# A change to a kernel

A Trainium2 kernel in Tile. Each change is traced through the code before it is run; then its result is given, and at the end why.

## The inputs

From the reference program:

~~~python
kernel_name = 'mk_conv_attn_hybrid_d4_conv_nchw96_3f3673'
~~~

The reference program's inputs, by name, type and shape:

~~~text
x: float32 [4, 96, 64, 64]
L0_conv_Win: float32 [192, 96]
L0_conv_conv_w: float32 [192, 1, 3, 3]
L0_conv_conv_b: float32 [192]
L0_conv_sel_w: float32 [4, 38, 192]
L0_conv_dt_w: float32 [4, 192, 6]
L0_conv_dt_b: float32 [4, 192]
L0_conv_A_logs: float32 [768, 16]
L0_conv_Ds: float32 [768]
L0_conv_ln_g: float32 [192]
L0_conv_ln_b: float32 [192]
L0_conv_Wout: float32 [96, 192]
L1_conv_w1: float32 [576, 96]
L1_conv_g1: float32 [576]
L1_conv_b1: float32 [576]
L1_conv_m1: float32 [576]
L1_conv_v1: float32 [576]
L1_conv_wd: float32 [576, 1, 3, 3]
L1_conv_gd: float32 [576]
L1_conv_bd: float32 [576]
L1_conv_md: float32 [576]
L1_conv_vd: float32 [576]
L1_conv_w2: float32 [96, 576]
L1_conv_g2: float32 [96]
L1_conv_b2: float32 [96]
L1_conv_m2: float32 [96]
L1_conv_v2: float32 [96]
L2_attn_w1: float32 [192, 96]
L2_attn_bn1_gamma: float32 [192]
L2_attn_bn1_beta: float32 [192]
L2_attn_bn1_mean: float32 [192]
L2_attn_bn1_var: float32 [192]
L2_attn_r: float32 [192, 192]
L2_attn_i: float32 [192, 192]
L2_attn_rb: float32 [192]
L2_attn_ib: float32 [192]
L2_attn_w2: float32 [96, 192]
L2_attn_bn2_gamma: float32 [96]
L2_attn_bn2_beta: float32 [96]
L2_attn_bn2_mean: float32 [96]
L2_attn_bn2_var: float32 [96]
L2_ffn_W1: float32 [384, 96]
L2_ffn_b1: float32 [384]
L2_ffn_W2: float32 [96, 384]
L2_ffn_b2: float32 [96]
L3_attn_Wqkv: float32 [96, 288]
L3_attn_bqkv: float32 [288]
L3_attn_Wff: float32 [96, 96]
L3_attn_bff: float32 [96]
L3_ffn_W1: float32 [384, 96]
L3_ffn_b1: float32 [384]
L3_ffn_W2: float32 [96, 384]
L3_ffn_b2: float32 [96]
~~~

## The kernel

This version passes the check below. Parts that the changes do not touch are left out, as marked.

~~~python
from contextlib import ExitStack, nullcontext
from itertools import chain
import numpy as np
import concourse.bass as bass
import concourse.tile as tile
from concourse import mybir
from concourse._compat import with_exitstack
F32 = mybir.dt.float32
F16 = mybir.dt.float16
F8 = mybir.dt.float8e5
AF = mybir.ActivationFunctionType
ALU = mybir.AluOpType
AX = mybir.AxisListType
PSUM = bass.MemoryType.PSUM
B, C, H, W = 4, 96, 64, 64
L = H * W
K, NS, R, DI = 4, 16, 6, 192
NE = R + 2 * NS
HID, NT1 = 576, 5
FF = 4 * C
CH = 512
NCH = L // CH
RPC = CH // W
NTOK = L // 128
NI, NJ = DI // 32, NS // 4
ROWB = 256
# ... lines 27 to 32 stand in the diff
WORK = {"weights": 47.0, "turn": 70.0, "front": 417.0, "conv": 447.0,
        "spectral": 111.2, "layer_2": 231.0, "product": 1.2, "layer_3": 153.6, "layer_3_turn": 223.6}
RATE = 6.0
SHARE = {"pe": (3.0, 3.2), "act": (2.4, 2.8), "dve": (1.5, 2.0)}
NQ, NG, NPAIR = 4, HID // 32, H // 2
COLS = [
    ("convb_a", 1), ("convb_b", 1), ("ds_a", 4), ("ds_b", 4), ("one", 1),
    ("lng_a", 1), ("lng_b", 1), ("lnb_a", 1), ("lnb_b", 1),
    ("gd", 5), ("bd", 5), ("md", 5), ("vd", 5),
# ... lines 42 to 51 left out
CST = [
    ("ident", 128), ("two", 128), ("cen_a", ROWB), ("cen_b", ROWB), ("stack", 32), ("diag", 32), ("grp", C), ("mean_a", C), ("mean_b", C),
    ("cen", 128), ("mean", 128), ("r1", 128), ("r2", 128), ("mask", C),
]
def _offsets(fields):
    at, out = 0, {}
# ... lines 58 to 66 left out
def hybrid_kernel(ctx: ExitStack, tc: tile.TileContext, a: dict):
    pe, ac, dv = ((lambda us, banks=0, ind=False, e=e: (e, us, banks, ind)) for e in ("pe", "act", "dve"))
    wait = lambda n: ("wait", n, 0, False)
    nc = tc.nc
    mm = nc.tensor.matmul
    act = nc.scalar.activation
    load = nc.sync.dma_start
    store = nc.sync.dma_start
    pool = lambda name, bufs=1, **kw: ctx.enter_context(tc.tile_pool(name=name, bufs=bufs, **kw))
# ... lines 76 to 78 left out
    dram2 = pool("dram2", bufs=2, space=bass.MemoryType.DRAM)
    BANKS = {"mm": 3, "da": 4, "y": 1}
    alone = []
    def turns(of):
        of.append(of.pop(0))
        return of[-1]
    def bank(tag="mm", turn=True):
        if alone and tag == "mm" and turn:
            tag = turns(alone)
        if tag == "mm":
            held_banks[0] += 1
        return psum.tile([128, CH], F32, name=f"ps_{tag}", tag=tag, bufs=BANKS[tag])
# ... lines 91 to 101 left out
        at = COL[name].start + i
        return cols[rows, at : at + 1]
    def load_row(out, name):
        load(out, a["rows"][:, ROW[name]].partition_broadcast(out.shape[0]))
        return out
    def rsqrt(out, var):
        act(out, var, AF.Ln, bias=eps[: out.shape[0]])
        act(out, out, AF.Exp, scale=-0.5)
    def batch_norm(s, t, g, b, m, v):
        yield ac(0.4)
        rsqrt(s, v)
        yield dv(0.3)
# ... lines 114 to 139 stand in the diff
        for i in range(sets):
            t = dram1.tile(shape, F32, name=f"{name}{i}")
            if zero is not None:
                zero(t)
            out.append(t)
        return out
    d_delta = [images(f"delta{k}_", [NCH, DI, CH], sets=3) for k in range(K)]
    d_du = [images(f"du{k}_", [NCH, DI, CH], sets=3) for k in range(K)]
    d_bc = [images(f"bc{k}_", [NCH, 2 * NS, CH], sets=3) for k in range(K)]
    d_y = [images(f"y{k}_", [NCH, 256, CH]) for k in range(K)]
    d_yt = images("yt_", [NCH, DI, CH])
    d_skip = images("skip_", [NCH, DI, CH], sets=B)
    d_x1 = images("x1_", [128, H + 2, W + 2], lambda t: store(t, a["padded"]))
    d_x2, d_half, d_x4 = (images(n, [C, L]) for n in ("x2_", "half_", "x4_"))
    def chunk(c):
        return slice(c * CH, (c + 1) * CH)
    def split(t):
        return t.rearrange("p (a b) -> p a b", a=RPC)
    def view(t, o, c):
        if o == 0:
            return split(t[:, chunk(c)])
# ... lines 161 to 175 left out
    wa2 = small.tile([128, 2, C], F32, name="wa2")
# ... lines 177 to 180 left out
    rib = small.tile([128, DI], F32, name="rib")
# ... lines 182 to 185 left out
    ffn = [(small.tile([128, FF], F8, name=f"w1q{n}"), small.tile([128, 3, C], F8, name=f"w2q{n}"),
            small.tile([128, 4], F32, name=f"bq{n}")) for n in range(2)]
    def scratch(t):
        at = 0
        def take(parts, *shape):
            nonlocal at
            n = int(np.prod(shape))
            at += n
            out = t[:parts, at - n : at]
            return out if len(shape) == 1 else out.rearrange("p (a b) -> p a b", b=shape[1])
        return take
    def first_weights():
        take = scratch(big("weights"))
        win = take(128, DI)
        load(win, a["win_t"])
        load_row(taps.rearrange("p t d -> p (t d)"), "convw")
        load(sel, a["sel"])
        load(dtw, a["dtw"])
        load(cst[:, : CS["grp"].start], a["cst"][:, : CS["grp"].start])
        load(cst[:, CS["grp"].stop :], a["cst"][:, CS["grp"].stop :])
# ... lines 206 to 208 left out
        load(pre, a["pre"])
# ... lines 210 to 216 left out
    def later_weights():
        for t, n in ((w1, "w1_t"), (w2, "w2_t"), (wkv, "wkv"), (wq, "wq_t"), (wff, "wff"), (wa2, "wa2_t")):
            load(t, a[n])
        take = scratch(big("weights"))
        wo_a, wo_b = take(128, C), take(64, C)
        load(wo_a, a["wout_t"][0:128])
        load(wo_b, a["wout_t"][128:DI])
# ... lines 224 to 231 left out
        yield dv(0.8)
# ... lines 233 to 236 left out
        for wc, lo in ((wc_a, 0), (wc_b, 128)):
# ... lines 238 to 241 left out
            yield dv(0.3)
            nc.vector.tensor_copy(wc, p[:, :C])
            free()
        yield ac(1.6)
        rsqrt(s1, v1)
        yield ac(0.4)
        rsqrt(v2r, v2r)
        yield dv(0.9)
        nc.vector.tensor_mul(s1, s1, g1)
        yield dv(0.9)
        nc.vector.tensor_mul(t1, m1, s1)
        yield dv(0.9)
        nc.vector.tensor_sub(t1, b1, t1)
        yield dv(1.1)
        nc.vector.tensor_mul(w1[:C], w1[:C], s1[:C])
        nc.vector.tensor_copy(w1[C : C + 1], t1[C : C + 1])
        yield dv(1.1)
# ... lines 259 to 272 left out
        for at in (0, 1):
# ... lines 274 to 277 left out
        for part in range(3):
# ... lines 279 to 303 left out
        for at in (0, 1):
# ... lines 305 to 313 left out
        for n, (w1f, w2f), (wq1, wq2, bq) in zip(("f2", "f3"), floats, ffn):
# ... lines 315 to 323 left out
    def later(out, t, then=None):
        to_store.append((out, t, then))
# ... lines 326 to 331 left out
    def ahead(n, first, items):
        items, got = list(items), []
        for i, item in enumerate(items):
            while len(got) < min(i + 1 + n, len(items)):
                got.append(first(items[len(got)]))
            yield item, got[i]
    def in_turn(items, make, matmuls, take, evict, depth=2, ready=None):
        made = []
        def oldest():
            p, item, at = made.pop(0)
            yield take[:3] + (at,)
            evict(p, item)
            free()
        items, n = iter(items), 0
        while True:
            while ready is not None and not ready(n):
                yield wait(1)
            item = next(items, None)
            if item is None:
                break
            yield make[:3] + (n > 0,)
            p = bank()
            matmuls(p, item)
            made.append((p, item, clock[0]))
            n += 1
            if len(made) == depth:
                yield from oldest()
        while made:
            yield from oldest()
# ... lines 361 to 403 left out
    def input_conv(b, u, c, there, done):
# ... lines 405 to 425 left out
        for e in (0, 1):
            for dup in (0, 64):
                yield ac(0.6)
                act(ub[dup : dup + 64, chunk(c + e)], p[64 * e : 64 * e + 64], AF.Identity,
                    bias=col("convb_b", rows=slice(64 * e, 64 * e + 64)))
        free()
        yield ac(4.8)
        with tc.high_priority():
            cs = slice(c * CH, (c + 2) * CH)
            act(ua[:, cs], ua[:, cs], AF.Silu)
            last = act(ub[:, cs], ub[:, cs], AF.Silu)
# ... lines 437 to 442 left out
    def scan_inputs(b, u, o, c, done):
# ... lines 444 to 451 left out
        mm(p, lhsT=sel[:, o, 0, :], rhs=view(ua, o, c), start=True, stop=False)
        mm(p, lhsT=sel[:, o, 1, :], rhs=view(ub, o, c), start=False, stop=True)
        yield ac(0.7)
        xd = tmp("xd")
        act(xd, p, AF.Identity, bias=col("one"))
# ... lines 457 to 459 left out
        for part in range(3):
# ... lines 461 to 477 left out
            nc.vector.scalar_tensor_tensor(p, p, 0.0, z, ALU.max, ALU.add)
            yield dv(0.85)
            g = tmp("g")
            nc.vector.tensor_mul(split(g), split(p), view(ub if part == 2 else ua, o, c))
            for rows, k, ch in at:
                later(d_du[k][i][c][ch], g[rows])
            yield ac(0.6)
            nc.scalar.copy(z, p)
            free(behind=True)
            for rows, k, ch in at:
                later(d_delta[k][i][c][ch], z[rows])
        traced[b].add((o, c))
    def turn(b):
        im = b % 2
        early = b == B - 1
        while scanned[b] < (2 if early else 3) * NCH:
            yield wait(1)
        parts = [big("ya"), big("yb")]
        for lo in (128, 0) if early else (0, 128):
            for t, k in zip(parts, (1, 3)):
                load(t[:, :L].rearrange("p (c l) -> p c l", c=NCH),
                     d_y[k][im][:, lo : lo + 128, :].rearrange("c p l -> p c l"))
            rows = not (early and lo == 128)
            def fetch(c):
                y, u = (t[:, L + c % 4 * CH : L + c % 4 * CH + CH] for t in parts)
                if rows:
                    load(y, d_y[0][im][c, lo : lo + 128])
                load(u[: min(128, DI - lo)], d_skip[b][c, lo : min(lo + 128, DI)])
                return y, u
            whole = lo == 0
            m, add = (128, const("ident")) if whole else (64, const("two")[:, :64])
            skip = skips[:, 0] if whole else skips[:64, 1, :64]
            def added(p, of):
                c, (y, u) = of
                p = p[:m]
                for n, t in enumerate(parts):
                    rhs = t[:, :L].rearrange("p (w h) -> p h w", h=H)[:, c * RPC : (c + 1) * RPC, :]
                    mm(split(p), lhsT=add, rhs=rhs, start=n == 0, stop=False)
                if rows:
                    mm(p, lhsT=add, rhs=y, start=False, stop=False)
                mm(p, lhsT=skip, rhs=u[: skip.shape[0]], start=False, stop=True)
            def stored(p, of):
                s = tmp("yrow")[:m]
                nc.scalar.copy(s, p[:m])
                later(d_yt[im][of[0]][lo : lo + m], s)
            chunks = ahead(1, fetch, range(NCH))
            ready = (lambda n: scanned[b] >= 2 * NCH + min(n + 2, NCH)) if early and rows else (lambda n: True)
            yield wait(10)
            yield from in_turn(chunks, pe(3.8, 1), added, ac(0.6), stored, ready=ready)
            yield wait(2)
    def scan_outputs(b, done):
        there = lambda c: scanned[b] >= 4 * NCH - c
        def fetch(c):
            out = []
            yt, y0, y2 = (of[b % 2][c] for of in (d_yt, d_y[0], d_y[2]))
            for part in (yt[:128], y2[:128], yt[128:], y2[128:]) + ((y0[128:],) if b == B - 1 else ()):
                s = arrival("ypart")
                load(s[: part.shape[0]], part)
                out.append(s[: part.shape[0]])
            return out
        coming = None
        for c in reversed(range(NCH)):
            while not there(c):
                yield wait(1)
            if coming is None:
                coming = fetch(c)
                yield wait(3)
            parts, coming = coming, None
            y = []
            for name, of in (("ident", parts[:2]), ("two", parts[2:])):
                yield pe(1.8, 1, name == "two")
                p = bank()
                for n, s in enumerate(of):
                    mm(p, lhsT=const(name, slice(0, s.shape[0])), rhs=s, start=n == 0, stop=n == len(of) - 1)
                yield ac(0.6)
                y.append(tmp("yrow"))
                nc.scalar.copy(y[-1], p)
                free()
            x = tmp("xc")
            load(x[:C], a["x"][b][:, chunk(c)])
            if c > 0 and there(c - 1):
                coming = fetch(c - 1)
            yield from output_norm(b, c, x, y)
            yield wait(1)
            done.add(c)
    def output_norm(b, c, x, y):
        im = b % 2
        q = []
        for lo in (0, 128):
# ... lines 567 to 570 left out
            yield ac(0.7)
            s = tmp("sq")
            act(s, p, AF.Square)
            free()
            q.append(s)
# ... lines 576 to 579 left out
        yield ac(1.3)
# ... lines 581 to 587 left out
        yield dv(0.7)
        nc.vector.tensor_mul(po[:C], r[:C], po[:C])
        yield dv(0.75)
        nc.vector.scalar_tensor_tensor(x[:C], po[:C], wout_bias, x[:C], ALU.add, ALU.add)
        free()
        later(d_x1[im][:C, 1 + c * RPC : 1 + (c + 1) * RPC, 1 : W + 1], split(x[:C]))
    def conv_block(b):
        im = b % 2
        held = {"read": 0}
# ... lines 597 to 602 stand in the diff
            held["ring"] = ring
            at = [(held["h"], 8 * 8 * (W + 2) + n * CH) for n in range(3)]
            at += [(held["w"], 6 * NG * 32 + 18 * (W + 2) + n * CH) for n in range(2)]
            held["spare"] = [t[:, lo : lo + CH] for t, lo in at]
            yield dv(0.3)
            for edge in (0, W + 1):
                nc.vector.memset(ring[:, :, :, edge : edge + 1], 0.0)
# ... lines 610 to 621 stand in the diff
                        yield wait(1)
                    yield pe(0.9, 1, True)
                    p = bank()
                    for n in range(4):
                        mm(p[32 * n : 32 * n + 32], lhsT=w1[:, 32 * g : 32 * g + 32], rhs=xin[:, n : n + 15 : 2, 1 : W + 1],
                           start=True, stop=True)
                    yield ac(0.6)
                    h = held["ring"][:, len(ready) % 8]
                    act(h[:, :, 1 : W + 1], split(p), AF.Relu)
                    free()
                    ready.append((h, clock[0]))
        def rows(c):
            h2 = []
            for q, groups in enumerate(quads):
# ... lines 636 to 642 stand in the diff
                    yield pe(2.7, 1, True)
                    p = bank()
                    for dx in range(3):
                        for n, (i, o) in enumerate(where):
                            mm(p[32 * n : 32 * n + 32], lhsT=held["wd"][:, groups[i], o, dx, :],
                               rhs=here[i][:, :, dx : dx + W], start=dx == 0, stop=dx == 2)
                    if out == outs[-1]:
                        held["read"] += len(groups)
                    yield ac(0.8)
                    h = held["spare"][len(h2) // 2] if len(h2) % 2 == 0 else tmp("h2")
                    act(h, p, AF.Relu, bias=td[:, q : q + 1], scale=sd[:, q : q + 1])
                    free()
                    h2.append(h)
            o = [tmp("o"), tmp("o")]
            for out in (0, 1):
# ... lines 658 to 661 left out
                        yield pe(1.8)
                    mm(po[:C], lhsT=w2[:, q, :], rhs=h2[2 * q + out], start=q == 0, stop=False)
                mm(po[:C], lhsT=w2[:, NQ + out, :], rhs=h2[2 * NQ], start=False, stop=True)
                for half in (0, 1):
                    yield dv(0.6)
                    nc.vector.scalar_tensor_tensor(
                        o[half].rearrange("p (r o w) -> p r o w", o=2, w=W)[:C, :, out, :],
                        split(po[:C])[:, 4 * half : 4 * half + 4, :], t2,
# ... lines 670 to 683 stand in the diff
            for _ in range(NCH):
                while not to_norm:
                    yield wait(1)
                x, c = to_norm.pop(0)
                yield from layer_norm(x[:C], xn_rows(c, C), C)
        return [Stage("conv", 4, norms(), scan_outputs(b, done), blocks(), expansions())]
    def layer_norm(x, out, rows=128):
        yield pe(0.9, 1)
        p = bank()
        mm(p, lhsT=const("cen", slice(0, x.shape[0])), rhs=x, start=True, stop=True)
        yield ac(0.7)
        r = tmp("r")
# ... lines 696 to 698 left out
        mm(v, lhsT=const("mean"), rhs=r, start=True, stop=True)
        yield ac(1.3)
        rsqrt(r, v)
        free()
        yield dv(0.85)
        if out.dtype == F8:
# ... lines 705 to 708 left out
    def feed_forward(x, weights):
        wq1, wq2, bq = weights
        xq = tmp("xq", (128, CH), F8)
        yield from layer_norm(x[:C], xq)
        hq = tmp("hq", (128, 3, CH), F8)
        for m in range(3):
            yield pe(0.5, 1, m > 0)
            p = bank()
            mm(p, lhsT=wq1[:, m * 128 : (m + 1) * 128], rhs=xq, start=True, stop=True)
            yield ac(0.65)
            acc = tmp("acc16", (128, CH), F16)
            nc.scalar.copy(acc, p)
            free()
            if alone or m == 1:
                yield dv(0.75)
                nc.vector.tensor_scalar(acc, acc, bq[:, m : m + 1], 0.0, ALU.add, ALU.max)
# ... lines 725 to 731 stand in the diff
                yield ac(0.65)
                nc.scalar.activation(hq[:, m, :], acc, AF.Copy, saturate=False)
        yield pe(1.4, 1)
        p = bank()
        for m in range(3):
            mm(p[:C], lhsT=wq2[:, m, :], rhs=hq[:, m, :], start=m == 0, stop=m == 2)
        yield ac(0.65)
# ... lines 739 to 750 stand in the diff
        mm(p[:C], lhsT=const("ident", slice(0, C))[:, :C], rhs=x[:C], start=False, stop=True)
        yield ac(0.65)
        nc.scalar.copy(x[:C], p[:C])
        free()
    def residual(p, x, bias):
        if alone:
            yield dv(0.75)
            nc.vector.scalar_tensor_tensor(x[:C], p[:C], bias, x[:C], ALU.add, ALU.add)
        else:
            mm(p[:C], lhsT=const("ident", slice(0, C))[:, :C], rhs=x[:C], start=False, stop=True)
            yield ac(0.65)
            act(x[:C], p[:C], AF.Identity, bias=bias)
        free()
    def load_x(src, c):
# ... lines 765 to 795 stand in the diff
                    for s in (0, 64):
# ... lines 797 to 849 stand in the diff
            yield from layer_norm(x[:C], xn_rows(c, C), C)
            kv = [tmp("kv"), tmp("kv")]
            for half, t in enumerate(kv):
                yield pe(0.9, 1, half > 0)
                p = bank()
                for n in (0, 1):
# ... lines 856 to 863 stand in the diff
            for n in range(4):
                of = kv[n // 2][:, 2 * C * (n % 2) : 2 * C * (n % 2) + 2 * C]
                mm(pg[:C, :C], lhsT=of[:, C:], rhs=of[:, :C], start=n == 0, stop=n == 3)
            yield dv(0.2)
            if "vk" not in small_sums:
                small_sums["vk"] = bp.tile([C, C], F32, name="vk", bufs=1)
                nc.vector.tensor_copy(small_sums["vk"], pg[:C, :C])
            else:
                nc.vector.tensor_add(small_sums["vk"], small_sums["vk"], pg[:C, :C])
            free()
        def product():
            vk = small_sums["vk"]
            yield dv(0.2)
            nc.vector.tensor_mul(vk, vk, const("mask", slice(0, C)))
            yield pe(0.3, 1)
            p = bank()
            mm(p[:C, :C], lhsT=vk, rhs=wff, start=True, stop=True)
            yield dv(0.2)
            m1 = tmp("m1")[:C, :C]
            nc.vector.tensor_copy(m1, p[:C, :C])
            free()
            yield pe(0.3, 1)
            p = bank()
            mm(p[: C + 1, :C], lhsT=wq, rhs=m1, start=True, stop=True)
            yield dv(0.2)
            nc.vector.tensor_copy(m2[: C + 1], p[: C + 1, :C])
            free()
        def layer_3(c):
            x = load_x(d_x4[im], c)
            yield wait(3)
            yield pe(1.8, 1)
            p = bank()
            mm(p[:C], lhsT=m2, rhs=xn_rows(c), start=True, stop=bool(alone))
# ... lines 897 to 908 stand in the diff
        u, there, done = [], set(), set()
        def memory():
            u.extend([big("ua")[:, :L], big("ub")[:, :L]])
            if b > 0:
                yield from normalised(b, arriving(b), there)
                return
            chunks = [(c, fetch_image(b, c, tmp)) for c in range(NCH)]
            load(cst[:, CS["grp"]], a["cst"][:, CS["grp"]])
            load(cols, a["cols"])
            first_weights()
            yield from group_norm(b, chunks)
            yield from normalised(b, chunks, there)
        streams = [memory()]
        for c in range(0, NCH, 2):
            streams.append(input_conv(b, u, c, there, done))
            for e in (c, c + 1):
                streams.append(scan_inputs(b, u, 0, e, done))
        streams += [scan_inputs(b, u, 1, c, done) for c in range(NCH)]
        return [Stage("front", 3 if b == 0 else 4, *streams)]
    PASSES = ((0, 1), (2,))
    scanned = [0] * B
    traced = [set() for _ in range(B)]
    def middle(b):
        return ([] if b >= 2 else [Stage("turn", 1, turn(b))]) + conv_block(b)
    def plan():
        stats = (group_norm(b, arriving(b)) for b in range(1, B))
        out = [Stage("weights", 2, later_weights(), *stats)] + front(1) + front(2)
# ... lines 936 to 939 left out
    def scans(stages):
        steps = []
        for b in range(B):
            for k in KORDER[b]:
                for n in range(NCH):
                    steps.append({"b": b, "k": k, "c": NCH - 1 - n if k >= 2 else n, "n": n, "BC": {}, "d": {}, "g": {}})
        units = []
        for number, step in enumerate(steps):
            step["at"] = number % (K * NCH)
            u = 0
            for which, chans in enumerate(PASSES):
                for j in range(NJ):
                    for i in chans:
                        units.append({"step": step, "number": number, "u": u, "j": j, "i": i, "pass": which,
                                      "pool": u in POOL_C})
                        u += 1
        def load_states(step, j):
            t = pair("rep_BC")
            of = d_bc[step["k"]][step["b"] % 3][step["c"], 8 * j : 8 * j + 8].rearrange("(s e) l -> s (e l)", e=2)
            load(t.rearrange("p e l -> p (e l)"), of.unsqueeze(0).to_broadcast([32, 4, 2 * CH]))
            step["BC"][j] = t
        def load_channels(step, i, name):
            t = pair(f"rep_{name}")
            of = (d_delta if name == "d" else d_du)[step["k"]][step["b"] % 3][step["c"], 64 * i : 64 * i + 64]
            load(t.rearrange("p e l -> p (e l)"),
                 of.rearrange("(p e) l -> p (e l)", e=2).unsqueeze(1).to_broadcast([32, 4, 2 * CH]))
            step[name][i] = t
        def need(step):
            while (step["k"] % 2, step["c"]) not in traced[step["b"]]:
# ... lines 969 to 978 left out
        both = lambda t: t.unsqueeze(1).to_broadcast([128, 2, CH])
        def inputs(x):
            x["db"] = pair("db")
            nc.gpsimd.tensor_mul(x["db"], x["step"]["g"][x["i"]], both(x["step"]["BC"][x["j"]][:, 0]))
        def decays(x, last):
            x["da"] = []
            for e in (0, 1):
                if last is not None:
                    keep(last, e)
                av = (x["step"]["k"] * NI + 2 * x["i"] + e) * NJ + x["j"]
                x["da"].append(bank("da"))
                act(x["da"][e], x["step"]["d"][x["i"]][:, e], AF.Exp, scale=aneg[:, av : av + 1])
        def states(x):
            step, u = x["step"], x["u"]
            order = slice(None, None, -1) if step["k"] >= 2 else slice(None)
            x["hc"] = pair("hc")
            x["h"] = [x["hc"][:, e] for e in (0, 1)] if x["pool"] else x["da"]
            for e in (0, 1):
                start = 0.0 if step["n"] == 0 else steps[x["number"] - 1]["last"][:, 2 * u + e : 2 * u + e + 1]
                nc.vector.tensor_tensor_scan(
                    x["h"][e][:, order], x["da"][e][:, order], x["db"][:, e, order], start, ALU.mult, ALU.add
                )
            if not x["pool"]:
                for e in (0, 1):
                    x["made"] = nc.vector.tensor_mul(x["hc"][:, e], x["h"][e], x["step"]["BC"][x["j"]][:, 1])
        def keep(x, e):
            step, u = x["step"], x["u"]
            if step["n"] < NCH - 1:
                if "last" not in step:
                    step["last"] = sp.tile([128, NI * NJ], F32, name="state")
                end = 0 if step["k"] >= 2 else CH - 1
                to = step["last"][:, 2 * u : 2 * u + 2]
                if not x["pool"]:
                    nc.scalar.copy(to[:, e : e + 1], x["h"][e][:, end : end + 1])
                elif e == 0:
                    nc.gpsimd.tensor_copy(to, x["hc"][:, :, end])
        def product(x):
            x["made"] = nc.gpsimd.tensor_mul(x["hc"], x["hc"], both(x["step"]["BC"][x["j"]][:, 1]))
        due = {}
        for at in range(1, len(units), 2):
            group = units[at - 1 : at + 1]
            when = at + 2
            due.setdefault(when, []).append(group)
        def sums(group):
            step, first, last = group[0]["step"], group[0]["j"] == 0, group[1]["j"] == NJ - 1
            if first:
# ... lines 1025 to 1027 left out
            for m in (1, 0):
                x = group[m]
                for e in (1, 0):
                    q = 2 * m + e
                    done = mm(y[32 * q : 32 * q + 32], lhsT=const("stack"), rhs=x["hc"][:, e],
                              start=first or (x["pass"] == 0 and x["j"] == 0), stop=last or (x["pass"] == 0 and x["j"] == NJ - 1))
                    if made is None:
                        made = group[0]["made"]
                        tc.add_manual_dep(done.ins, made.ins.name, mybir.DependencyInfo(
# ... lines 1037 to 1039 left out
            if last:
# ... lines 1041 to 1043 left out
                for m in (0, 1):
                    at = 128 * group[0]["pass"] + 64 * m
                    later(to[at : at + 64].rearrange("(p e) l -> e p l", e=2), yt[64 * m : 64 * m + 64],
# ... lines 1047 to 1049 left out
        behind = middle(B - 1)
# ... lines 1051 to 1057 left out
        for slot in range(len(units) + 6):
            clock[0] = slot
            x = units[slot] if slot < len(units) else None
            if x is not None:
                if x["u"] == 0:
                    last = len(units) - NCH * PC
                    if slot < last:
                        rate = max(RATE, sum(s.work for s in stages if s not in behind) / (last - slot))
# ... lines 1066 to 1076 left out
            if 0 < slot <= len(units):
                if units[slot - 1]["pool"]:
                    product(units[slot - 1])
            if slot + 2 < len(units):
                inputs(units[slot + 2])
            if x is not None:
                states(x)
            for group in due.get(slot, ()):
# ... lines 1085 to 1091 left out
            while owed > 0.0:
                did = advance(stages)
                if did is None:
# ... lines 1095 to 1098 left out
    room = {e: most for e, (_, most) in SHARE.items()}
    class Stage:
        def __init__(self, name, width, *streams):
            self.name, self.width, self.waiting = name, width, list(streams)
            self.work = WORK[name]
            self.active = []
        def fill(self):
            if to_store:
                return True
            while self.waiting and len(self.active) < self.width:
                stream = {"steps": self.waiting.pop(0), "was": "wait", "at": clock[0]}
                stream["next"] = next(stream["steps"], None)
                if stream["next"] is not None:
                    self.active.append(stream)
            return bool(self.active)
        def step(self, stream):
            engine, us, _, _ = stream["next"]
            stream["was"], stream["next"] = engine, next(stream["steps"], None)
            stream["at"] = clock[0]
            if stream["next"] is None:
                self.active.remove(stream)
            if engine == "wait":
                return 0.0
            self.work = max(self.work - us, 0.0)
            return us
    def fits(stream):
        engine, us, banks, ind = stream["next"]
        if engine == "wait":
            return clock[0] >= stream["at"] + us
        was, at = stream["was"], stream["at"]
        if type(ind) is int:
# ... lines 1130 to 1134 left out
    def advance(stages):
        while stages and not stages[0].fill():
            stages.pop(0)
        if stages:
            banks_left = BANKS["mm"] - held_banks[0]
            for stream in stages[0].active:
                engine, us, banks, _ = stream["next"]
# ... lines 1142 to 1150 left out
    def force(stages):
        while not stages[0].fill():
            stages.pop(0)
        active = stages[0].active
        flush()
        for n, stream in enumerate(active):
            if not stream["next"][2] or clock[0] < 0 or alone or held_banks[0] + stream["next"][2] <= BANKS["mm"]:
                active.append(active.pop(n))
                stages[0].step(stream)
                break
        flush()
    stages = front(0)
    while not traced[0].issuperset([(0, 0), (0, 1)]):
        force(stages)
# ... lines 1165 to 1171 stand in the diff
            force(stages)
        else:
            stages.pop(0)
def _constants():
    f = np.float32
    i64 = np.arange(64)
    def pack(fields, width, values):
        out = np.zeros((128, width), f)
        for name, v in values.items():
            s = fields[name]
            out[: v.shape[0], s] = v
# ... lines 1183 to 1186 left out
    r1 = np.block([[c, -s], [s, c]])
    r2 = np.block([[c, s], [-s, c]])
    padded = np.zeros((128, H + 2, W + 2), f)
    padded[C, 1:-1, 1:-1] = 1.0
    wide = np.pad(cen, ((0, 0), (0, ROWB - DI)))
    cst = pack(CS, NCS, {
# ... lines 1193 to 1197 left out
        "r1": r1, "r2": r2, "mask": np.kron(np.eye(6), np.full((16, 16), 0.25)),
# ... lines 1199 to 1201 left out
    etab = np.concatenate([np.concatenate([c, -s], 2), np.concatenate([s, c], 2)], 0)
    gtab = np.concatenate([c, -s], 0)
    return {"cst": cst, "etab": etab.astype(f), "gtab": gtab.astype(f), "zeros": np.zeros((64, L), f), "padded": padded}
def _layout(v):
    def column(x):
        x = np.asarray(x)
        x = x.reshape(x.shape[0], -1)
        return np.pad(x, ((0, 128 - x.shape[0]), (0, 0)))
    def tiles(x, n):
        x = np.asarray(x)
        x = np.pad(x, [(0, n * 128 - x.shape[0])] + [(0, 0)] * (x.ndim - 1))
        return np.moveaxis(x.reshape(n, 128, *x.shape[1:]), 0, 1)
    def rows128(x, first=0):
        return np.pad(x, [(first, 128 - first - x.shape[0])] + [(0, 0)] * (x.ndim - 1))
# ... lines 1216 to 1222 left out
    one = np.zeros(128, np.float32)
    one[[38, 102]] = 1.0
    wd = np.zeros((4, 32, NG, 2, 3), np.float32)
# ... lines 1226 to 1228 left out
    cols = {
        "convb_a": l0["conv_b"][:128], "convb_b": np.tile(l0["conv_b"][128:], 2), "one": one,
# ... lines 1231 to 1245 left out
    rows = {
# ... lines 1247 to 1249 left out
        "rd": np.diagonal(l2["r"]), "id": np.diagonal(l2["i"]),
# ... lines 1251 to 1255 left out
    sel = np.zeros((128, 2, 2, 128), np.float32)
    dtw = np.zeros((128, K, DI), np.float32)
    for k in range(K):
        at = 64 * (k // 2)
# ... lines 1260 to 1263 left out
    out = {
        "x": np.asarray(v["x"]).reshape(B, C, L),
        "cols": np.concatenate([column(cols[n]) for n, _ in COLS], 1),
        "pre": np.concatenate([column(cols[n]) for n, _ in PREP], 1),
        "rows": np.concatenate([np.asarray(rows[n]).reshape(1, -1) for n, _ in ROWS], 1),
# ... lines 1269 to 1273 left out
        "rib": np.stack([l2["rb"], l2["ib"]]),
        "wkv": rows128(np.concatenate([wqkv[:, C:], bqkv[None, C:]], 0)),
        "wq_t": np.concatenate([wqkv[:, :C], bqkv[None, :C]], 0).T,
        "wff": l3["Wff"],
    }
    for n, w in ff.items():
        out[f"{n}_w1_t"] = rows128(w["W1"].T)
        out[f"{n}_w2_t"] = tiles(w["W2"].T, 3)
    out.update(_constants())
    return {k: np.ascontiguousarray(x) for k, x in out.items()}
def kernel(**inputs):
# ... lines 1285 to 1291 stand in the diff
    }
    a["out"] = nc.dram_tensor("out", (B, C, L), F32, kind="ExternalOutput").ap()
    with tile.TileContext(nc) as tc:
        hybrid_kernel(tc, a)
    r = run_bass_kernel_spmd(nc, [{f"in_{n}": x for n, x in arrays.items()}], core_ids=[0])
    return r.results[0]["out"].reshape(B, C, H, W)
~~~

## The check

Each version is built for the chip and then run in the instruction-level simulator with its race detector on. The run must end, and the outputs must be finite and agree with the reference within bounds. A version can fail by a data race, a semaphore race, a deadlock, NaN or inf, wrong values, a read of memory that it has not written, or a refusal by the build. The simulator fills memory that was never written with NaN and refuses most reads of bytes that still belong to an earlier tile. Tile gives a tile its slot at its first write; tiles of one tag take their slots in the order in which the code first writes them, while other ready work may be reordered; a deadlock over slots is found when the kernel is built.

## Change 1, to the kernel above

~~~diff
--- before.py
+++ after.py
@@ -27,6 +27,7 @@
 KORDER = [(0, 1, 3, 2)] * (B - 1) + [(1, 3, 0, 2)]
 SCAN = {"rep_d": 3, "rep_g": 3, "rep_BC": 5, "db": 3, "hc": 5}
 POOL_C = (1, 3, 6, 8, 10)
+LAST = {"tab": 24, "more": 6}
 TMP, IN = 10, 5
 PC = NI * NJ // 2
 PAIRS = K * NCH * PC
@@ -114,26 +115,33 @@
         nc.vector.tensor_mul(s, s, g)
         nc.vector.tensor_mul(t, m, s)
         nc.vector.tensor_sub(t, b, t)
-    sp = pool("scan", bufs=2)
     bp = pool("beside", bufs=2)
+    scan_room = ExitStack()
+    sp = scan_room.enter_context(tc.tile_pool(name="scan", bufs=2))
+    last_room = []
     xp = small.tile([128, H + 2, W + 2], F32, name="xp")
     nc.gpsimd.memset(xp, 0.0)
     nc.gpsimd.memset(xp[C : C + 1], 1.0)
     xn = xp[:, 1 : H + 1, 1 : W + 1]
     def xn_rows(c, rows=128):
         return xn[:rows, c * RPC : (c + 1) * RPC, :]
+    thirds = ["last", "beside", "beside"]
     def big(name):
+        if last_room and turns(thirds) == "last":
+            return last_room[0].tile([128, 6144], F32, name=name, tag="big", bufs=1)
         return bp.tile([128, 6144], F32, name=name, tag="big", bufs=2)
     def pair(tag):
         return sp.tile([128, 2, CH], F32, name=tag, tag=tag, bufs=SCAN[tag])
     spare = []
     def tmp(name, shape=(128, CH), dtype=F32):
-        if alone and dtype == F32:
+        if last_room and dtype == F32:
             tag = turns(spare)
-            if tag in SCAN:
-                return pair(tag)[:, 0, : shape[1]]
+            if tag in LAST:
+                return last_room[0].tile([128, CH], F32, name=name, tag=tag, bufs=LAST[tag])[:, : shape[1]]
         return bp.tile(list(shape), dtype, name=name, tag="tmp", bufs=TMP)
     def arrival(name):
+        if "tab" in spare:
+            return last_room[0].tile([128, CH], F32, name=name, tag="tab", bufs=LAST["tab"])
         return bp.tile([128, CH], F32, name=name, tag="in", bufs=IN)
     def images(name, shape, zero=None, sets=2):
         out = []
@@ -597,6 +605,7 @@
         quads = [list(range(q, min(q + 4, NG))) for q in range(0, NG, 4)]
         def memory():
             held["w"], held["h"] = big("wd"), big("h1")
+            held["xin"] = {}
             load(held["w"][:, : 6 * NG * 32].rearrange("p (g m) -> p g m", m=32), diags)
             ring = held["h"][:, : 8 * 8 * (W + 2)].rearrange("p (s r w) -> p s r w", s=8, r=8)
             held["wd"] = held["w"][:, : 6 * NG * 32].rearrange("p (g o x m) -> p g o x m", g=NG, o=2, x=3)
@@ -610,12 +619,15 @@
         def expansions():
             yield from memory()
             for c in reversed(range(NCH // 2)):
-                while max(2 * c - 1, 0) not in done or held.get("xin") is not None:
+                while max(2 * c - 1, 0) not in done or len(held["xin"]) > (1 if last_room else 0):
                     yield wait(1)
                 at = 6 * NG * 32
-                xin = held["w"][:, at : at + 18 * (W + 2)].rearrange("p (r w) -> p r w", r=18)
+                if last_room:
+                    xin = last_room[0].tile([128, 18 * (W + 2)], F32, name="xin", tag="xin", bufs=2)
+                else:
+                    xin = held["w"][:, at : at + 18 * (W + 2)]
+                xin = held["xin"][c] = xin.rearrange("p (r w) -> p r w", r=18)
                 load(xin, d_x1[im][:, 16 * c : 16 * c + 18, :])
-                held["xin"] = xin
                 yield wait(3)
                 for g in range(NG):
                     while len(ready) - held["read"] == 8:
@@ -636,7 +648,7 @@
                 first = held["read"]
                 while len(ready) < first + len(groups) or (ready[first + len(groups) - 1][1] == clock[0] and not alone):
                     yield wait(1)
-                xin, here = held["xin"], [h for h, _ in ready[first : first + len(groups)]]
+                xin, here = held["xin"][c], [h for h, _ in ready[first : first + len(groups)]]
                 outs = (0, 1) if len(groups) == 4 else (0,)
                 for out in outs:
                     where = [(i, out) for i in range(4)] if len(groups) == 4 else [(i, o) for o in (0, 1) for i in (0, 1)]
@@ -670,14 +682,14 @@
                         xin[:C, 8 * half + 1 + out : 8 * half + 8 + out : 2, 1 : W + 1], ALU.add, ALU.add,
                     )
                 free()
-            held["xin"] = None
+            held["xin"].pop(c)
             for half in (0, 1):
                 later(d_x2[im][:C, chunk(2 * c + half)], o[half][:C])
                 to_norm.append((o[half], 2 * c + half))
         done, to_norm, ready = set(), [], []
         def blocks():
             for c in reversed(range(NCH // 2)):
-                while held.get("xin") is None:
+                while c not in held.get("xin", ()):
                     yield wait(1)
                 yield from rows(c)
         def norms():
@@ -725,7 +737,7 @@
             else:
                 yield ac(0.65)
                 act(acc, acc, AF.Relu, bias=bq[:, m : m + 1])
-            if alone and m == 1:
+            if alone:
                 yield dv(0.75)
                 nc.vector.tensor_copy(hq[:, m, :], acc, saturate=False)
             else:
@@ -739,12 +751,14 @@
         acc = tmp("acc16", (128, CH), F16)
         nc.scalar.copy(acc[:C], p[:C])
         free()
-        yield ac(0.65)
-        act(acc[:C], acc[:C], AF.Identity, bias=bq[:C, 3:4])
         if alone:
+            yield dv(0.4)
+            nc.vector.tensor_scalar(acc[:C], acc[:C], bq[:C, 3:4], None, ALU.add)
             yield dv(0.9)
             nc.vector.tensor_add(x[:C], x[:C], acc[:C])
             return
+        yield ac(0.65)
+        act(acc[:C], acc[:C], AF.Identity, bias=bq[:C, 3:4])
         yield pe(1.4, 1)
         p = bank()
         mm(p[:C], lhsT=ident16, rhs=acc[:C], start=True, stop=False)
@@ -765,31 +779,43 @@
         x = arrival("xc")
         load(x[:C], src[:C, chunk(c)])
         return x
+    def copied(n, out, of):
+        if last_room and n % 2:
+            nc.vector.tensor_copy(out, of)
+        else:
+            nc.scalar.copy(out, of)
+    tabs = {}
+    def tables(name, per, n):
+        def table(g):
+            t = arrival("tab")
+            load(t, a[name][:, g * per : g * per + per, :])
+            return t.rearrange("p (a b) -> p a b", a=per)
+        if not last_room:
+            return ahead(2, table, range(n))
+        if name not in tabs:
+            tabs[name] = [(g, table(g)) for g in range(n)]
+        return iter(tabs[name])
     def spectral(b, hh):
         im = b % 2
         tok = xn.rearrange("p a b -> p b a")
         hs = slice(hh * C, (hh + 1) * C)
-        d = big("d").rearrange("p (h n) -> p h n", h=C)
+        at = {}
         def times(p, g):
             for e in range(4):
                 for s in (0, 64):
                     mm(p[s : s + 64, e * C : (e + 1) * C], lhsT=tok[:, g * 4 + e, :], rhs=wa1[:, hs],
                        start=True, stop=True)
         def diagonal(p, g):
+            d = at["d"]
             nc.vector.scalar_tensor_tensor(
                 d[:, :, g * 4 : g * 4 + 4].rearrange("p h n -> p n h"),
                 p[:, : 4 * C].rearrange("p (n h) -> p n h", n=4), 0.0,
                 rdid[:, hs].unsqueeze(1).to_broadcast([128, 4, C]), ALU.max, ALU.mult,
             )
             if g == 0:
-                for at in (0, 64):
-                    one = d[at : at + 1, :, 0]
-                    nc.vector.tensor_add(one, one, rib[at : at + 1, hs])
-        yield from in_turn(range(16), pe(0.7, 1), times, dv(0.8), diagonal)
-        def table(name, g, n):
-            t = arrival("tab").rearrange("p (a b) -> p a b", a=n)
-            load(t, a[name][:, g * n : g * n + n, :])
-            return t
+                for row in (0, 64):
+                    one = d[row : row + 1, :, 0]
+                    nc.vector.tensor_add(one, one, rib[row : row + 1, hs])
         def transform(of, r):
             def product(p, g):
                 for e in range(8):
@@ -797,53 +823,68 @@
                         mm(p[s : s + 64, e * 64 : (e + 1) * 64], lhsT=of[:, g * 8 + e, :],
                            rhs=const(r)[:, s : s + 64], start=True, stop=True)
             return product
-        tables = ahead(2, lambda g: table("etab", g, 4), range(16))
-        first = next(tables)
-        z = big("z").rearrange("p (k h) -> p k h", k=64)
-        yield from in_turn(
-            range(C // 8), pe(0.7, 1), transform(d, "r1"), ac(1.1),
-            lambda p, g: nc.scalar.copy(z[:, :, g * 8 : g * 8 + 8], p.rearrange("p (h k) -> p k h", h=8)))
-        f = big("f").rearrange("p (h k) -> p h k", h=C)
-        def twiddled(p, of):
-            g, tab = of
-            for e in range(4):
-                mm(p[:, e * C : (e + 1) * C], lhsT=tab[:, e, :], rhs=z[:, g * 4 + e, :], start=True, stop=True)
-        yield from in_turn(
-            chain([first], tables), pe(0.7, 1), twiddled, ac(0.9),
-            lambda p, of: act(f[:, :, of[0] * 4 : of[0] * 4 + 4].rearrange("p h k -> p k h"),
-                              p[:, : 4 * C].rearrange("p (k h) -> p k h", k=4), AF.Relu))
-        tables = ahead(2, lambda g: table("gtab", g, 8), range(8))
-        first = next(tables)
-        v = big("v").rearrange("p (n h) -> p n h", n=64)
-        yield from in_turn(
-            range(C // 8), pe(0.7, 1), transform(f, "r2"), ac(1.1),
-            lambda p, g: nc.scalar.copy(v[:, :, g * 8 : g * 8 + 8].rearrange("p n h -> p h n"),
-                                        p.rearrange("p (h n) -> p h n", h=8)))
-        yf = big("y")[:, :L]
-        y = yf.rearrange("p (a b) -> p a b", a=64)
-        load(yf[C:], a["zeros"][: 128 - C])
-        def back(p, of):
-            g, tab = of
-            for e in range(8):
-                mm(p[:C, e * 64 : (e + 1) * 64], lhsT=v[:, g * 8 + e, :], rhs=tab[:, e, :], start=True, stop=True)
-        yield from in_turn(
-            chain([first], tables), pe(1.2, 1), back, ac(1.1),
-            lambda p, of: nc.scalar.copy(y[:C, :, of[0] * 8 : of[0] * 8 + 8].rearrange("p a b -> p b a"),
-                                         p[:C].rearrange("p (b a) -> p b a", b=8)))
-        halves_of[b] = yf
-        if hh == 0:
-            later(d_half[im], yf[:C])
+        def multiplied():
+            at["d"] = big("d").rearrange("p (h n) -> p h n", h=C)
+            yield from in_turn(range(16), pe(0.7, 1), times, dv(0.8), diagonal)
+        def turned():
+            at["e"] = tables("etab", 4, 16)
+            at["first"] = next(at["e"])
+            z = at["z"] = big("z").rearrange("p (k h) -> p k h", k=64)
+            yield from in_turn(
+                range(C // 8), pe(0.7, 1), transform(at["d"], "r1"), ac(1.1),
+                lambda p, g: copied(g, z[:, :, g * 8 : g * 8 + 8], p.rearrange("p (h k) -> p k h", h=8)))
+        def twiddled():
+            z = at["z"]
+            f = at["f"] = big("f").rearrange("p (h k) -> p h k", h=C)
+            def product(p, of):
+                g, tab = of
+                for e in range(4):
+                    mm(p[:, e * C : (e + 1) * C], lhsT=tab[:, e, :], rhs=z[:, g * 4 + e, :], start=True, stop=True)
+            def rectified(p, of):
+                out = f[:, :, of[0] * 4 : of[0] * 4 + 4].rearrange("p h k -> p k h")
+                p = p[:, : 4 * C].rearrange("p (k h) -> p k h", k=4)
+                if last_room and of[0] % 2:
+                    nc.vector.tensor_scalar(out, p, 0.0, None, ALU.max)
+                else:
+                    act(out, p, AF.Relu)
+            yield from in_turn(chain([at["first"]], at["e"]), pe(0.7, 1), product, ac(0.9), rectified)
+        def turned_back():
+            at["g"] = tables("gtab", 8, 8)
+            at["first"] = next(at["g"])
+            v = at["v"] = big("v").rearrange("p (n h) -> p n h", n=64)
+            yield from in_turn(
+                range(C // 8), pe(0.7, 1), transform(at["f"], "r2"), ac(1.1),
+                lambda p, g: copied(g, v[:, :, g * 8 : g * 8 + 8].rearrange("p n h -> p h n"),
+                                    p.rearrange("p (h n) -> p h n", h=8)))
+        def summed():
+            v = at["v"]
+            yf = big("y")[:, :L]
+            y = yf.rearrange("p (a b) -> p a b", a=64)
+            load(yf[C:], a["zeros"][: 128 - C])
+            def back(p, of):
+                g, tab = of
+                for e in range(8):
+                    mm(p[:C, e * 64 : (e + 1) * 64], lhsT=v[:, g * 8 + e, :], rhs=tab[:, e, :], start=True, stop=True)
+            yield from in_turn(
+                chain([at["first"]], at["g"]), pe(1.2, 1), back, ac(1.1),
+                lambda p, of: copied(of[0], y[:C, :, of[0] * 8 : of[0] * 8 + 8].rearrange("p a b -> p b a"),
+                                     p[:C].rearrange("p (b a) -> p b a", b=8)))
+            halves_of[b, hh] = yf
+            if hh == 0 and not last_room:
+                later(d_half[im], yf[:C])
+        return [multiplied(), turned(), twiddled(), turned_back(), summed()]
     halves_of = {}
     def layers_2_and_3(b):
         im = b % 2
         small_sums = {}
         def layer_2(c):
-            x, first = load_x(d_x2[im], c), load_x(d_half[im], c)
+            x = load_x(d_x2[im], c)
+            first = halves_of[b, 0][:, chunk(c)] if alone else load_x(d_half[im], c)
             yield wait(3)
             yield pe(2.7, 1)
             p = bank()
             mm(p[:C], lhsT=wa2[:C, 0, :], rhs=first[:C], start=True, stop=False)
-            mm(p[:C], lhsT=wa2[:, 1, :], rhs=halves_of[b][:, chunk(c)], start=False, stop=bool(alone))
+            mm(p[:C], lhsT=wa2[:, 1, :], rhs=halves_of[b, 1][:, chunk(c)], start=False, stop=bool(alone))
             yield from residual(p, x, ta2)
             yield from feed_forward(x, ffn[0])
             later(d_x4[im][:C, chunk(c)], x[:C])
@@ -856,8 +897,12 @@
                     for e in (0, 1):
                         mm(p[64 * e : 64 * e + 64, 2 * C * n : 2 * C * n + 2 * C],
                            lhsT=xn[:, c * RPC + 4 * half + 2 * n + e, :], rhs=wkv, start=True, stop=True)
-                yield ac(0.6)
-                nc.scalar.copy(t[:, : 4 * C], p[:, : 4 * C])
+                if alone:
+                    yield dv(0.6)
+                    nc.vector.tensor_copy(t[:, : 4 * C], p[:, : 4 * C])
+                else:
+                    yield ac(0.6)
+                    nc.scalar.copy(t[:, : 4 * C], p[:, : 4 * C])
                 free()
             yield pe(0.9, 1)
             pg = bank()
@@ -897,12 +942,20 @@
             yield from residual(p, x, col("bff", rows=slice(0, C)))
             yield from feed_forward(x, ffn[1])
             later(a["out"][b][:, chunk(c)], x[:C])
-        return [
-            Stage("spectral", 1, spectral(b, 0)),
-            Stage("spectral", 1, spectral(b, 1)),
-            Stage("layer_2", 3, *(layer_2(c) for c in range(NCH))),
+        halves = [spectral(b, 0), spectral(b, 1)]
+        if b == B - 1:
+            def both():
+                for parts in zip(*halves):
+                    for part in parts:
+                        yield from part
+                spare[:] = ["tab", "tab", "more"]
+            spectra = [Stage("spectral", 1, both())]
+        else:
+            spectra = [Stage("spectral", 1, chain(*parts)) for parts in halves]
+        return spectra + [
+            Stage("layer_2", 4 if b == B - 1 else 3, *(layer_2(c) for c in range(NCH))),
             Stage("product", 1, product()),
-            Stage("layer_3", 3, *(layer_3(c) for c in range(NCH))) if b not in (1, 2) else
+            Stage("layer_3", 4 if b == B - 1 else 3, *(layer_3(c) for c in range(NCH))) if b not in (1, 2) else
             Stage("layer_3_turn", 4, turn(b + 1), *(layer_3(c) for c in range(NCH))),
         ]
     def front(b):
@@ -1165,7 +1218,9 @@
     with tc.manual_schedule(engines={nc.tensor.engine, nc.scalar.engine, nc.vector.engine, nc.gpsimd.engine, nc.sync.engine}):
         scans(stages)
     alone += ["mm", "da", "da", "mm", "mm", "da", "da", "y"]
-    spare += ["tmp", "rep_d", "tmp", "rep_BC", "tmp", "hc"]
+    scan_room.close()
+    last_room.append(pool("last"))
+    spare += ["tmp", "more"]
     stages += layers_2_and_3(B - 1)
     while stages:
         if stages[0].fill():
@@ -1285,7 +1340,7 @@
     import concourse.bacc as bacc
     from concourse.bass_utils import run_bass_kernel_spmd
     arrays = _layout(inputs)
-    nc = bacc.Bacc("TRN2", target_bir_lowering=False, num_devices=1)
+    nc = bacc.Bacc("TRN2", target_bir_lowering=False, num_devices=1, dynamic_dma_scratch_size=1024)
     a = {
         n: nc.dram_tensor(f"in_{n}", x.shape, mybir.dt.from_np(x.dtype), kind="ExternalInput").ap()
         for n, x in arrays.items()
~~~

### Trace

1. The hunks, in order.
- `LAST` gives two tags in a new pool: `tab` 24 and `more` 6.
- Pool `scan` moves behind `beside` into `scan_room`. `big` rotates over `thirds`. `tmp` uses `LAST` tags. `arrival` uses tag `tab` of the new pool if `"tab" in spare`, else tag `in` of `beside`.
- The conv block turns `held["xin"]` into a dict keyed by c, with tag `xin` (2 slots) once `last_room` exists.
- `feed_forward` sends casts and the last bias to the Vector engine when `alone`.
- `copied`, `tabs` and `tables` are new. `spectral` returns five generators and names its buffers through `at`.
- `layer_2` reads `halves_of[b, 0]` directly when `alone`. The kv copies move to Vector.
- The last image runs both halves in `both()`, and the stage widths become 4.
- After the scan, `scan_room.close()`, `last_room.append(pool("last"))` and `spare += ["tmp", "more"]`.
- The DMA scratch becomes 1024.

2. Pool order. `scan` is entered after `beside` in the printed lines, so closing it before the outer stack is last-in first-out. Its tags in the printed lines are the `pair` ones and `state`, all used within `scans`. What `yt` is lies in left-out lines. The conv of image 3 can still be open, but its tiles come from `big`, `tmp` and `arrival`, which live in `beside` until `last_room` is filled.

3. Space. Over the printed tags, `scan` is 19 pairs of 4096 B = 77824 B plus 2 x 96 B of state, 78016 B. `last` is 24 x 2048 + 6 x 2048 + 24576 + 2 x 4768 (4752 padded to 32 B) = 95552 B. Over the printed tags, growth is 17536 B. The Trainium skill's SBUF page puts the descriptor scratch at 16 KiB, so a scratch of 1024 returns about 15360 B. Over the printed tags, the net growth is about 2.1 KiB. The tiles of pool `small` are partly left out, so the total cannot be formed. It stays a modest risk.

4. The `xin` dict. `memory()` sets `held["xin"] = {}`, and `blocks` tests `c not in held.get("xin", ())`, which is true before `memory` has run. For c=3 inside the scan, the limit is `len > 0`, one image at a time, as before. After the scan, two entries are allowed and tag `xin` has 2 slots. `rows(c)` pops its own c after its last read in code order. Could an old `xin` in `held["w"]` clash with a new one? The new one lies in another pool, so it cannot.

5. Is each `big` legal under rotation? Suppose `wd` and `h1` hold the two `beside` slots. `turns(thirds)` then returns last, beside, beside, and repeats.
- d0 goes to last, d1 and z0 to beside (after wd and h1).
- z1 goes to last after d0, whose last reader is `turned` of half 0.
- f0 takes d1's slot and f1 takes z0's slot.
- v0 goes to last after z1, and v1 and y0 go to beside after f0 and f1.
- y1 goes to last after v0, which `summed` of half 0 has read.
Every predecessor's last reader comes earlier in the code. At the end y0 and y1 are held in different pools, so `layer_2` finds both. The large buffers do not block one another, provided the readers themselves can run.

6. New operands. `tensor_scalar(acc[:C], ..., ALU.add)` works in SBUF at fp16. `copied` on Vector has one PSUM input and an SBUF output. The `rectified` form, max with 0, equals Relu. The kv `tensor_copy` writes fp32 SBUF from PSUM. The PSUM page permits Vector reads with one PSUM input, so these are legal in that respect.

7. The tables. The last image calls `tables("etab", 4, 16)` with `last_room` filled, so `if not last_room: return ahead(2, ...)` is passed over. Then `tabs[name] = [(g, table(g)) for g in range(n)]` traces 16 loads at once, each into `arrival("tab")`. Which tag do they take? The argument `"tab"` is only a name. The test is `"tab" in spare`. After the scan, `spare` is `["tmp", "more"]`, and rotating it adds nothing. `spare[:] = ["tab", "tab", "more"]` runs at the end of `both()`, after all parts. So these tiles take `bp.tile(..., tag="in", bufs=IN)` with IN = 5, and not the 24 slots of `tab`.

8. First trips. Loads t0 to t4 take the five slots once earlier `in` tiles are released. Load t5 needs one of t0 to t4 released; take t0, the others being alike. The readers of t0 are `twiddled` of half 0 at g=0, and, because the second call returns `iter(tabs[name])` over the same list, `twiddled` of half 1 at g=0. The release depends on both accessors.

9. Can half 1 at g=0 run before t5 is there? Its matmul writes a bank from `bank()`. In code order it stands after all 16 matmul groups of half 0. `turns(alone)` spreads banks over tags mm (3), da (4) and y (1), and each tag's tiles are first written in code order. Half 0's g=5 to g=15 cover eleven consecutive turns of an eight-entry rotation, so they include mm, da and y. Whatever tag half 1's g=0 gets, a bank of that tag belongs to a half 0 group at g of 5 or more, whose matmul reads t5 or later. That first write cannot come before the t5 load.

10. A second path closes the same loop. f1 takes z0's slot, and z0 is released only after half 0's g=15 matmul, which reads t15. Its load stands behind load t5 in the code order of the tag, which leads back to half 1's g=0. With half 1's first eviction writing f1, the bank rotation is held as well. Reordering ready work frees nothing, because t0 has a reader that waits on t5.

11. Middle and last trips. `gtab` has 8 tables in the same 5 slots and is shared in the same way, so g=5 would wait on half 1's `summed` at g=0, with the same shape. After `both()`, `arrival` and `tmp` do use `tab` with 24 slots, where four streams cause no such hold. The earlier images still use `ahead(2, ...)`, at most three tables live, within 5.

12. Weighing. The slot cycle over tag `in` holds on every schedule: load t5 waits for one of t0 to t4, such as t0, t0 waits for half 1's g=0 matmul, and that waits behind a half 0 matmul at g of 5 or more, which needs t5 or a later table. It would be found when the kernel is built. The only rival is a refusal for space from step 3, whose total cannot be formed. The forecast is a deadlock over slots.

Verdict before the run: it deadlocks (chance of passing: 4 in 100).

### Result

The version deadlocked.

~~~text
DeadlockException: Deadlock detected!
Tile tab_44497 (needed by I-44498, InstDMACopy from kernel.py::791) is waiting for a slot of tag 'in' of pool 'beside' (bufs=5); all of that tag's slots are held by tab_44487, tab_44489, tab_44491, tab_44493, tab_44495.
If the tiles on a line above must be live at the same time, raise bufs= for their tag or give some of them another tag.
  line 1349, in kernel: with tile.TileContext(nc) as tc:
~~~

## Trying a fix

Steps 7 to 9 found this fault. The message's tab_44497 is t5, refused a slot of tag 'in' (bufs=5) while tab_44487 to tab_44495 hold t0 to t4. The 16 etab and 8 gtab tables must take the 24 slots of tag `tab` before `spare` changes.

~~~diff
--- before.py
+++ after.py
@@ -141,5 +141,5 @@
         return bp.tile(list(shape), dtype, name=name, tag="tmp", bufs=TMP)
     def arrival(name):
-        if "tab" in spare:
+        if "tab" in spare or (last_room and name == "tab"):
             return last_room[0].tile([128, CH], F32, name=name, tag="tab", bufs=LAST["tab"])
         return bp.tile([128, CH], F32, name=name, tag="in", bufs=IN)
~~~

The 16 tables of `etab` and 8 of `gtab` now fill exactly the 24 slots of tag `tab`, so no table waits for another's readers. Later chunks reuse those slots after both halves have read them. Tag sizes are unchanged, so the patch adds no space. Remaining risks are the SBUF total, which rests partly on left-out lines, and a hidden slot cycle among the four streams of layers 2 and 3; both look smaller than the cured fault. Chance of passing: 85 in 100.

The patched version passed the check.

The run confirms that 24 slots hold the shared tables, that the build finds room, and that no hidden slot cycle stops it; the patched version was not run on a chip. The patch cures the fault and gives up no part of the change. The cause's "must take the 24 slots" is too strong: a large enough `IN` would also end the wait, if space allowed. One edit moves the tables of both `etab` and `gtab` to tag `tab`.

## Why change 1 failed

The settled slot rule decides: a tile takes its slot at its first write, in code order within a tag, so tiles that are live together must fit the `bufs` of that tag. Before the change each half loaded its own tables through `ahead(2, ...)`, two ahead of the one in use. At most three were live at once, within the five slots of tag `in`.

On a chip. The build stops while the instructions are being ordered, so no program exists and nothing reaches a chip.

The trace in hindsight. The forecast was right. Step 7 decided it, by taking "tab" as a mere name and dating when it enters `spare`; steps 8 and 9 close the cycle.

Step 10 is false where it says "A second path closes the same loop". Half 1's group 0 matmul writes a bank and reads z1 and t0; its eviction is what writes f1. So f1 waits on that chain, but the matmul does not wait on f1, and step 9 alone closes the cycle.

The space doubt of step 3 is settled for the build: the patched version passed with the same pools, and the recount over the printed tags gives 95552 - 78016 - 15360 = 2176 B of net growth, which leaves out whatever the unseen lines allocate in pool `scan`. Step 11's "with the same shape" is not shown. `gtab` has groups 5 to 7 beyond the five slots, three turns of the bank rotation, which need not include the tag of half 1's group 0. Whether that wait closes depends on where the rotation stands; the patch removes it in any case. Step 2 left the tag of `yt` to unseen lines.

To carry over. When a change preloads a whole list of tiles or shares it between two consumers, work out which tag and how many slots each allocation gets at that moment, including when any flag list it tests is filled. Compare the tiles that must be live together with that tag's `bufs`.
